# A change to a kernel

A Trainium2 kernel in raw Bass. Each change is traced through the code before it is run; then its result is given, and at the end why.

## The inputs

From the reference program:

~~~python
kernel_name = 'mk_early_fusion_embed_d1_tok_img512_r4_d51876'
~~~

The reference program's inputs, by name, type and shape:

~~~text
x: float32 [64, 96, 96, 3]
x_txt: int32 [64, 32]
L0_tok_conv_w: float32 [16, 16, 15, 128]
L0_tok_conv_b: float32 [128]
L0_tok_gamma: float32 [128]
L0_tok_beta: float32 [128]
L0_tok_dense_w: float32 [128, 128]
L0_tok_dense_b: float32 [128]
L0_txt_bin_embeddings: float32 [51, 128]
L0_txt_w1: float32 [1, 128]
L0_txt_b1: float32 [128]
L0_txt_w2: float32 [128, 128]
L0_txt_b2: float32 [128]
L0_attn_expand: float32 [128, 544]
L0_attn_project: float32 [256, 128]
L0_attn_position_bias_mult: float32 []
L0_ffn_gamma: float32 [128]
L0_ffn_beta: float32 [128]
L0_ffn_Wd: float32 [64, 128, 128]
L0_ffn_spline_bases: float32 [64, 128, 16]
L0_ffn_spline_slopes: float32 [64, 128, 16]
L0_ffn_Wu: float32 [64, 128, 128]
L0_ffn_scale: float32 [64]
~~~

## The kernel

This version passes the check below. Parts that the changes do not touch are left out, as marked.

~~~python
from contextlib import ExitStack
import numpy as np
import concourse.bass as bass
from concourse import mybir
F32 = mybir.dt.float32
BF16 = mybir.dt.bfloat16
I32 = mybir.dt.int32
ALU = mybir.AluOpType
ACT = mybir.ActivationFunctionType
AX = mybir.AxisListType
P = 128
D = 128
B = 64
# ... lines 14 to 17 left out
S_IMG = GRID_W * GRID_W
S_TXT = 32
S = S_IMG + S_TXT
N = B * S
GB = 4
NG = B // GB
GI = GB * S_IMG
HI = GI // 2
GT = GB * S_TXT
GS = GB * S
WIN = PATCH + 2
KCH = 8
KP = (WIN * WIN - 4) * CH // KCH
BINS = 51
NB = BINS - 1
QK = 16
KOFF = 32
E = 64
CL = 8
TPC = E // CL
GRID = 16
T = N // P
TT = 2 * P
NT2 = N // TT
ST = 32
NTILE = -(-(E + (N - E) // ST) // 8) * 8
# ... lines 44 to 51 left out
HUGE = 3.0e38
# ... lines 53 to 55 left out
TOK, SCL = 2 * D, 2 * D + 1
def fixed(g):
    return isinstance(g, int)
def pipelined(eng, n, stages, unroll=2):
    stages = sorted(stages, key=lambda at: -at[0])
    depth = stages[0][0]
    head = -(-(depth + unroll) // unroll) * unroll
    rest = (n - head) // unroll * unroll + head
    def peeled(i):
        for lag, stage in stages:
            if 0 <= i - lag < n:
                stage(i - lag, (i - lag) % unroll)
    for i in range(head):
        peeled(i)
    with eng.Fori(head // unroll, rest // unroll) as turn:
        for u in range(unroll):
            for lag, stage in stages:
                stage(turn * unroll + (u - lag), (u - lag) % unroll)
    for i in range(rest, n + depth):
        peeled(i)
def free_again(eng, sem, g, slots):
    if not fixed(g) or g >= slots:
        eng.wait_ge(sem, g - slots + 1)
# ... lines 79 to 81 left out
def build(nc, t, out):
    with ExitStack() as ctx:
# ... lines 84 to 87 left out
        bank = [ctx.enter_context(nc.psum_tensor(f"bank{i}", [P, 512], F32)) for i in range(8)]
# ... lines 89 to 92 left out
        before = sb("before", [P, P], BF16)
        upto = sb("upto", [E, E], BF16)
        ones_bf = sb("ones_bf", [P, P], BF16)
        tie = sb("tie", [P, E])
        tile_no = sb("tile_no", [E, NTILE])
        rel = sb("rel", [S, S])
        causal = sb("causal", [S, S])
        veil = sb("veil", [S, S])
        mask = sb("mask", [S, S])
        pbm = sb("pbm", [P, 1])
        eps = sb("eps", [P, 3])
        cols = sb("cols", [P, 9])
        w2 = sb("w2", [P, D])
        bins_t = sb("bins_t", [P, NB])
        bins = sb("bins", [BINS, D])
        x_col = sb("x_col", [GT, NG], I32)
        is0 = sb("is0", [GT, NG])
        not0 = sb("not0", [GT, NG])
# ... lines 111 to 113 left out
        project = sb("project", [P, 2, D])
        scale_row = sb("scale_row", [P, E])
        hT = sb("hT", [P, N])
        nxT = sb("nxT", [P, N])
        gates_all = sb("gates_all", [P, T * ROW])
        gate_loc = gates_all[:, 0:N]
# ... lines 120 to 125 stand in the diff
        upto_here = nxT[:, 0:E * T]
        place_of = nxT[:, E * T:2 * E * T]
        big = sb("big", [P, RING * KCH * GI + 5 * KCH * D])
        patches = big[0:KP, 0:RING * KCH * GI].rearrange("p (r k n) -> p r k n", r=RING, k=KCH)
        w5 = big[0:KP, RING * KCH * GI:].rearrange("p (s k) -> p s k", s=5)
        LOOK = 2 * GRID // 2 * SI
        look = big[:, 0:2 * LOOK].rearrange("p (r a k n) -> p r a k n", r=2, a=2, k=GRID // 2)
        s_a = sb("s_a", [P, 2, GS])
        s_b = sb("s_b", [P, 2, GS])
        s_c = sb("s_c", [P, 2, GS])
        s_d = sb("s_d", [P, 2, GS])
        s_e = sb("s_e", [P, 2, GS])
        s_f = sb("s_f", [P, 2, GS])
        s_g = sb("s_g", [P, 2, GS])
        s_v = sb("s_v", [P, 2, GB * D])
        roots = sb("roots", [P, 2, 8])
        recips = sb("recips", [P, 2, 8])
        signs = sb("signs", [P, 2, TT], BF16)
        keys = sb("keys", [P, 2, 2 * E])
        best = sb("best", [P, 2, 2])
        small = sb("small", [P, 2, 8])
# ... lines 147 to 161 left out
        token_no = sb("token_no", [P, T], I32)
# ... lines 163 to 167 left out
        bits = h2T[:, 0:4 * SI].bitcast(I32).rearrange("p (b n) -> p b n", n=SI)
        plus1 = h2T[:, 4 * SI:5 * SI]
        cell_at = h2T[:, 5 * SI:6 * SI]
        below = h2T[:, 6 * SI:7 * SI]
        inside = h2T[:, 7 * SI:8 * SI]
        s_ld = {k: sem(f"ld_{k}") for k in ("const", "text", "image", "attn", "route")}
        s_patch = [sem(f"patch{i}") for i in range(RING)]
        names = """conv_used fold_done fold_step setup_step mask_ready
            hid_ready enc_mm enc_ready sim_mm top_ready exp_ready prob_step prob_ready pt_mm pt_ready
# ... lines 177 to 179 left out
            ctr1_mm ctr1_ready var1_mm root1_ready recip1_ready spread1_mm x1_ready nx1_ready hx_ready
# ... lines 181 to 183 left out
            ctr2_mm ctr2_ready var2_mm root2_ready recip2_ready spread2_mm x2_ready res_ready xf_ready sign_ready
# ... lines 185 to 194 left out
        COLS = dict(w1=0, b1=1, b2=2, conv_b=3, tok_gamma=4, tok_beta=5, dense_b=6, ffn_gamma=7, ffn_beta=8)
        def col(name):
            return cols[:, COLS[name]:COLS[name] + 1]
        def cols_of(g, width):
            return bass.ds(g * width, width)
        sig_buf = wts[:, :, :, 0:D]
# ... lines 201 to 210 stand in the diff
            sp.dma_start(eps[:, :], t["eps"]).then_inc(s_ld["const"], 16)
            sp.dma_start(w5, t["w5"]).then_inc(s_ld["image"], 16)
            sp.dma_start(dense[:, :], t["dense"]).then_inc(s_ld["image"], 16)
            for g in range(NG):
                if g >= RING:
                    sp.wait_ge(s["conv_mm"], g - RING + 1)
                sp.dma_start(patches[:, g % RING], t["patches"][g]).then_inc(s_patch[g % RING], 16)
            for c in range(E // SIG_C):
                if c >= 2:
                    sp.wait_ge(s["sig_red"], c - 1)
                sp.dma_start(sig_buf[:, c % 2],
                             t["packs"][c * SIG_C:(c + 1) * SIG_C, :, 0:D].rearrange("e p h -> p e h")
                             ).then_inc(s_sig[c % 2], 16)
            sp.wait_ge(s["owner_ready"], 1)
            sp.wait_ge(s["sig_red"], E // SIG_C)
            def load_packs(g, par):
                free_again(sp, s["y_mm"], g, WR)
                for j in range(TI):
                    e = sp.value_load(owner[0:1, bass.ds(g * TI + j, 1)], min_val=0, max_val=E - 1)
                    sp.dma_start(wts[:, par, j, :], t["packs"][bass.ds(e, 1)].rearrange("e p w -> (e p) w")
                                 ).then_inc(s_wts[par], 16)
            def load_rows(g, par):
                if fixed(g) and g == 0:
                    sp.wait_ge(s["scattered"], 16 * T)
                if not fixed(g) or g >= WR:
                    sp.wait_ge(s_stored[par], (g - par) * (32 // WR))
                sp.dma_start(rows_in[:, par],
                             slots[bass.ds(g * SI, SI), :].rearrange("(a p) c -> p a c", p=P)
                             ).then_inc(s_rows[par], 16)
            pipelined(sp, NI, [(0, load_packs), (1, load_rows)], unroll=WR)
            for k in range(WR):
                sp.wait_ge(s_stored[k], 32 * len(range(k, NI, WR)))
        @block.gpsimd
        def _(pool):
            pool.memset(blank, 0.0).then_inc(s["zero_set"], 1)
            pool.wait_ge(s["zero_set"], 1)
            pool.memset(blank[:, :, TOK:TOK + 1].bitcast(I32), N).then_inc(s["blank_set"], 1)
            pool.wait_ge(s["blank_set"], 1)
            some = P * 2 * WR
            for c in range(0, SLOTS, some):
                n = min(some, SLOTS - c)
# ... lines 252 to 257 stand in the diff
                pool.tensor_tensor(here, here, s_d[:, par], ALU.add).then_inc(s["hx_ready"], 1)
            pipelined(pool, NG, [(3, add_norm)])
            def add_res(g, par):
                pool.wait_ge(s["x2_ready"], g + 1)
# ... lines 262 to 268 stand in the diff
            pool.wait_ge(s["scale_ready"], NT2)
            pool.wait_ge(s["numbered"], 1)
            for i in range(T):
                pool.indirect_dma_start(slots[:, :], bass.IndirectOffsetOnAxis(ap=slot_i[:, i:i + 1], axis=0),
                                        rows[:, i, :], None).then_inc(s["scattered"], 16)
            def store(g, par):
                pool.wait_ge(s["y_ready"], 2 * g + 2)
                here = rows_out[:, par % 2]
                pool.tensor_tensor(here, here, rows_in[:, par, :, D:2 * D], ALU.add).then_inc(s["row_ready"], 1)
# ... lines 278 to 281 left out
                        out[:, :], bass.IndirectOffsetOnAxis(ap=rows_in[:, par, a, TOK:TOK + 1].bitcast(I32), axis=0),
                        here[:, a, :], None, bounds_check=N - 1, oob_is_err=False).then_inc(s_stored[par], 16)
            pipelined(pool, NI, [(2, store)], unroll=WR)
        @block.scalar
        def _(act):
            for name, dst in (("rel", rel), ("causal", causal), ("veil", veil), ("expand", expand)):
# ... lines 288 to 299 stand in the diff
                act.activation(s_a[:, par, 0:GT], x_txt[:, cols_of(g, GT)], ACT.Relu, bias=col("b1"),
                               scale=col("w1")).then_inc(s["hid_ready"], 1)
            def encoded(g, par):
                act.wait_ge(s["enc_mm"], g + 1)
                free_again(act, s["sim_mm"], g, 2)
                act.activation(s_b[:, par, 0:GT], bank[0][:, 0:GT], ACT.Identity, bias=col("b2")
                               ).then_inc(s["enc_ready"], 1)
# ... lines 307 to 320 stand in the diff
                act.activation(s_a[:, par, 0:GI], bank[0][:, 0:GI], ACT.Identity, bias=col("conv_b")
                               ).then_inc(s["conv_ready"], 1)
            def centred(g, par):
                act.wait_ge(s["ctr_mm"], g + 1)
                free_again(act, s["norm_ready"], g, 2)
                act.activation(s_b[:, par, 0:GI], bank[1][:, 0:GI], ACT.Copy).then_inc(s["ctr_ready"], 1)
                act.activation(s_c[:, par, 0:GI], bank[1][:, 0:GI], ACT.Square).then_inc(s["ctr_ready"], 1)
            def root(g, par):
                act.wait_ge(s["var_mm"], g + 1)
                free_again(act, s["recip_ready"], g, 2)
                act.activation(roots[0:HI, par, 0:2], bank[2][0:HI, 0:2], ACT.Sqrt, bias=eps[0:HI, 0:1]
                               ).then_inc(s["root_ready"], 1)
            def image_out(g, par):
                act.wait_ge(s["dense_mm"], g + 1)
# ... lines 335 to 347 stand in the diff
                free_again(act, s["recip1_ready"], g, 2)
                v = bank[1][0:S, 0:GB]
                act.activation(roots[0:S, par, 0:GB], v, ACT.Sqrt, bias=eps[0:S, 1:2]
                               ).then_inc(s["root1_ready"], 1)
                act.activation(roots[0:S, par, GB:2 * GB], v, ACT.Sqrt, bias=eps[0:S, 2:3], scale=1.0 + EPS
                               ).then_inc(s["root1_ready"], 1)
            pipelined(act, NG, [(0, centred1), (1, root1)])
            def gates(g, par):
                act.wait_ge(s["pre_mm"], g + 1)
                act.activation(gate_loc[:, cols_of(g, GS)], bank[4 + par][:, 0:GS], ACT.Gelu
                               ).then_inc(s["gate_ready"], 1)
                act.activation(gate_v[:, cols_of(g, GS)], bank[6 + par][:, 0:GS], ACT.Gelu
                               ).then_inc(s["gate_ready"], 1)
            pipelined(act, NG, [(0, gates)])
            def q_out(g, par):
                act.wait_ge(s["qk_mm"], g + 1)
                free_again(act, s["s_mm"], g, 2)
                act.activation(s_a[0:QK, par], bank[0][0:QK, 0:GS], ACT.Copy).then_inc(s["q_ready"], 1)
            def v_out(g, par):
                act.wait_ge(s["vt_mm"], g + 1)
                free_again(act, s["av_mm"], g, 2)
                act.activation(s_v[0:S, par], bank[3][0:S, :], ACT.Copy).then_inc(s["v_ready"], 1)
            def soft_exp(g, par):
                act.wait_ge(s["shifted_ready"], g + 1)
                act.activation(s_d[0:S, par], s_d[0:S, par], ACT.Exp).then_inc(s["expd_ready"], 1)
            def p_out(g, par):
                act.wait_ge(s["pp_mm"], g + 1)
                free_again(act, s["av_mm"], g, 2)
                act.activation(s_c[0:S, par], bank[5][0:S, 0:GS], ACT.Copy).then_inc(s["pp_ready"], 1)
            def attended(g, par):
# ... lines 378 to 388 stand in the diff
                free_again(act, s["recip2_ready"], g, 2)
                v = bank[1][:, 0:2]
                act.activation(roots[:, par, 0:2], v, ACT.Sqrt, bias=eps[:, 1:2]).then_inc(s["root2_ready"], 1)
                act.activation(roots[:, par, 2:4], v, ACT.Sqrt, bias=eps[:, 2:3], scale=1.0 + EPS
                               ).then_inc(s["root2_ready"], 1)
            def affine(g, par):
                act.wait_ge(s["x2_ready"], g + 1)
                free_again(act, s["turn_mm"], g, 2)
                act.activation(s_c2[:, par], s_xn[:, par], ACT.Identity, bias=col("ffn_beta"),
                               scale=col("ffn_gamma")).then_inc(s["xf_ready"], 1)
                act.wait_ge(s["xf_ready"], g + 1)
                act.activation(signs[:, par], s_c2[:, par], ACT.Sign).then_inc(s["sign_ready"], 1)
            def turned(g, par):
                act.wait_ge(s["turn_mm"], g + 1)
                pair = rows[:, bass.ds(g * 2, 2), :]
                act.activation(pair[:, :, 0:D], bank[4][:, 0:TT].rearrange("p (i d) -> p i d", d=D), ACT.Copy
                               ).then_inc(s["xf_out"], 1)
                act.activation(pair[:, :, D:2 * D], bank[5][:, 0:TT].rearrange("p (i d) -> p i d", d=D), ACT.Copy
# ... lines 407 to 413 stand in the diff
                act.activation(s_a[:, par % 2, 0:SI], bank[0][:, 0:SI], ACT.Copy).then_inc(s["x3_ready"], 1)
            def cell(g, par):
                act.wait_ge(s["h3_mm"], g + 1)
                free_again(act, s["spline_ready"], g, 2)
                act.activation(s_b[:, par % 2, 0:SI], bank[1][:, 0:SI], ACT.Sigmoid).then_inc(s["cell_ready"], 1)
            def fill(g, par):
                for a in range(2):
                    tab = wts[:, par, :, 2 * D + a * GRID:2 * D + (a + 1) * GRID:2]
                    act.activation(look[:, par % 2, a].rearrange("p k (j n) -> p k j n", n=ST),
                                   spread_to(tab.rearrange("p j k -> p k j"), 3, ST),
                                   ACT.Copy).then_inc(s["fill_ready"], 1)
            def y_out(g, par):
# ... lines 426 to 429 left out
                for a in range(2):
                    act.activation(rows_out[:, par % 2, a], bank[2][:, a * D:(a + 1) * D], ACT.Copy,
                                   scale=rows_in[:, par, a, SCL:SCL + 1]).then_inc(s["y_ready"], 1)
            pipelined(act, NI, [(0, x_out), (0, cell), (0, fill), (2, y_out)], unroll=WR)
        @block.tensor
        def _(pe):
            def mm(o, l, r, start=True, stop=True):
                return pe.matmul(o, l, r, start=start, stop=stop)
            pe.wait_ge(s_ld["text"], 16 * 6)
            pe.wait_ge(s_ld["const"], 16 * 4)
            def encode(g, par):
                pe.wait_ge(s["hid_ready"], g + 1)
                free_again(pe, s["enc_ready"], g, 1)
# ... lines 443 to 450 stand in the diff
                pe.transpose(bank[2][:, 0:GT], s_d[:, par, 0:P], ident[:, :]).then_inc(s["pt_mm"], 1)
            def embed(g, par):
# ... lines 453 to 459 stand in the diff
            pe.wait_ge(s["fold_done"], 1)
            folded = w5[:, 0, :].rearrange("p (k n) -> p k n", k=KCH)
            def conv(g, par):
                r = par % RING
                pe.wait_ge(s_patch[r], (g - par) * (16 // RING) + 16)
                free_again(pe, s["conv_ready"], g, 1)
                for k in range(KCH):
                    last = mm(bank[0][:, 0:GI], folded[:, k, :], patches[:, r, k, :], k == 0, k == KCH - 1)
                last.then_inc(s["conv_mm"], 1)
            def centre_y(g, par):
# ... lines 470 to 472 left out
                mm(bank[1][:, 0:GI], centre[:, :], s_a[:, par % 2, 0:GI]).then_inc(s["ctr_mm"], 1)
            def variance(g, par):
                pe.wait_ge(s["ctr_ready"], 2 * g + 2)
                free_again(pe, s["root_ready"], g, 1)
                for j in range(2):
                    last = mm(bank[2][0:HI, j:j + 1], s_c[:, par % 2, j * HI:(j + 1) * HI], c128[:, 0:1])
                last.then_inc(s["var_mm"], 1)
            def spread(g, par):
                pe.wait_ge(s["recip_ready"], g + 1)
                free_again(pe, s["norm_ready"], g, 1)
                for j in range(2):
                    last = mm(bank[3][:, j * HI:(j + 1) * HI],
                              recips[0:HI, par % 2, j:j + 1].broadcast_to([HI, P]), ident[0:HI, 0:HI])
                last.then_inc(s["spread_mm"], 1)
            def dense_mm(g, par):
                pe.wait_ge(s["norm_ready"], g + 1)
                free_again(pe, s["img_ready"], g, 1)
                mm(bank[4][:, 0:GI], dense[:, :], s_d[:, par % 2, 0:GI]).then_inc(s["dense_mm"], 1)
            pipelined(pe, NG, [(0, conv), (1, centre_y), (2, variance), (3, spread), (4, dense_mm)], unroll=RING)
            pe.wait_ge(s["img_ready"], NG)
            def centre_h(g, par):
                if not fixed(g) or g >= 1:
                    pe.wait_ge(s["ctr1_ready"], 2 * g)
                mm(bank[0][:, 0:GS], centre[:, :], hT[:, cols_of(g, GS)]).then_inc(s["ctr1_mm"], 1)
            def variance1(g, par):
                pe.wait_ge(s["ctr1_ready"], 2 * g + 2)
                if not fixed(g) or g >= 1:
                    pe.wait_ge(s["root1_ready"], 2 * g)
                for j in range(GB):
                    last = mm(bank[1][0:S, j:j + 1], s_c[:, par, j * S:(j + 1) * S], c128[:, 0:1])
# ... lines 503 to 519 stand in the diff
                mm(bank[6 + par][:, 0:GS], expand[:, 3 * P:4 * P], nxT[:, cols_of(g, GS)]
                   ).then_inc(s["pre_mm"], 1)
            pipelined(pe, NG, [(0, gate_mm)])
            pe.wait_ge(s["gate_ready"], 2 * NG)
            def qk_lin(g, par):
                here = nxT[:, cols_of(g, GS)]
                free_again(pe, s["q_ready"], g, 1)
                free_again(pe, s["k_ready"], g, 1)
                mm(bank[0][0:64, 0:GS], expand[:, 4 * P:4 * P + 64], here).then_inc(s["qk_mm"], 1)
                free_again(pe, s["vT_ready"], g, 1)
                mm(bank[1][:, 0:GS], expand[:, 0:P], here)
                mm(bank[2][:, 0:GS], expand[:, P:2 * P], here).then_inc(s["lin_mm"], 1)
            def values_scores(g, par):
                pe.wait_ge(s["vT_ready"], g + 1)
                free_again(pe, s["v_ready"], g, 1)
                for j in range(GB):
                    last = pe.transpose(bank[3][0:S, j * D:(j + 1) * D], s_b[:, par, j * S:(j + 1) * S], ident[:, :])
                last.then_inc(s["vt_mm"], 1)
# ... lines 538 to 541 left out
                for j in range(GB):
                    at = slice(j * S, (j + 1) * S)
                    last = mm(bank[4][0:S, at], s_a[0:QK, par, at], s_f[0:QK, par, at])
                last.then_inc(s["s_mm"], 1)
            def turn_probs(g, par):
                pe.wait_ge(s["p_ready"], g + 1)
                free_again(pe, s["pp_ready"], g, 1)
                for j in range(GB):
                    at = slice(j * S, (j + 1) * S)
                    last = pe.transpose(bank[5][0:S, at], s_g[0:S, par, at], ident[0:S, 0:S])
                last.then_inc(s["pp_mm"], 1)
            def attend(g, par):
# ... lines 554 to 556 left out
                for j in range(GB):
                    at = slice(j * S, (j + 1) * S)
                    last = mm(bank[6][:, at], s_v[0:S, par, j * D:(j + 1) * D], s_c[0:S, par, at])
                last.then_inc(s["av_mm"], 1)
            def project_mm(g, par):
                pe.wait_ge(s["at_ready"], g + 1)
# ... lines 563 to 569 stand in the diff
                if not fixed(g) or g >= 1:
                    pe.wait_ge(s["ctr2_ready"], 2 * g)
                mm(bank[0][:, 0:TT], centre[:, :], h2T[:, cols_of(g, TT)]).then_inc(s["ctr2_mm"], 1)
            def variance2(g, par):
                pe.wait_ge(s["ctr2_ready"], 2 * g + 2)
                if not fixed(g) or g >= 1:
                    pe.wait_ge(s["root2_ready"], 2 * g)
                for j in range(2):
                    last = mm(bank[1][:, j:j + 1], s_c[:, par, j * P:(j + 1) * P], c128[:, 0:1])
                last.then_inc(s["var2_mm"], 1)
            def spread2(g, par):
                pe.wait_ge(s["recip2_ready"], g + 1)
                free_again(pe, s["x2_ready"], g, 1)
                for a in range(2):
                    for j in range(2):
                        last = mm(bank[2 + a][:, j * P:(j + 1) * P],
                                  recips[:, par, 2 * a + j:2 * a + j + 1].broadcast_to([P, P]), ident[:, :])
                last.then_inc(s["spread2_mm"], 1)
            def turn_score(g, par):
# ... lines 589 to 594 left out
                for j in range(2):
                    at = slice(j * P, (j + 1) * P)
                    mm(bank[6][:, j * E:(j + 1) * E], signs[:, par, at], w_cl[:, :], True, False)
                    mm(bank[6][:, j * E:(j + 1) * E], signs[:, par, at], w_tile[:, :], False, True
                       ).then_inc(s["score_mm"], 1)
                for j in range(2):
                    at = slice(j * P, (j + 1) * P)
# ... lines 602 to 608 stand in the diff
            pe.wait_ge(s["route_dve"], 3)
            mm(bank[1][:, 0:E], ntile[:, 1:2].broadcast_to([E, P]), before[0:E, 0:E], True, False)
            mm(bank[1][:, 0:E], before[:, :], cnt[:, :], False, True)
            mm(bank[2][0:E, 0:1], upto[:, :], ntile[:, 0:1]).then_inc(s["route_mm"], 1)
            pe.wait_ge(s["route_dve"], 5)
            mm(bank[3][:, 0:NTILE], ones_bf[0:E, :], started[:, :]).then_inc(s["route_mm"], 1)
            pe.wait_ge(s["res_out"], NT2)
            def turn_rows(g, par):
                pe.wait_ge(s_rows[par], (g - par) * (16 // WR) + 16)
                free_again(pe, s["x3_ready"], g, 1)
                for a in range(2):
                    last = pe.transpose(bank[0][:, a * P:(a + 1) * P], rows_in[:, par, a, 0:D], ident[:, :])
                last.then_inc(s["turn3_mm"], 1)
            def down(g, par):
# ... lines 623 to 625 left out
                for j in range(TI):
                    at = slice(j * ST, (j + 1) * ST)
                    last = mm(bank[1][:, at], wts[:, par, j, 0:D], s_a[:, par % 2, at])
                last.then_inc(s["h3_mm"], 1)
            def up(g, par):
                pe.wait_ge(s["spline_ready"], g + 1)
                if not fixed(g) or g >= 1:
                    pe.wait_ge(s["y_ready"], 2 * g)
                for j in range(TI):
                    a, q = j // 4, j % 4
                    last = mm(bank[2][q * ST:(q + 1) * ST, a * D:(a + 1) * D],
                              s_c[:, par % 2, j * ST:(j + 1) * ST], wts[:, par, j, D:2 * D])
                last.then_inc(s["y_mm"], 1)
# ... lines 639 to 657 stand in the diff
                free_again(dve, s["pt_mm"], g, 2)
                dve.reciprocal(small[:, par, 2:3], small[:, par, 1:2]).then_inc(s["prob_step"], 1)
                dve.tensor_copy(s_d[:, par, 0:1], is0[:, bass.ds(g, 1)]).then_inc(s["prob_step"], 1)
                dve.tensor_copy(small[:, par, 3:4], not0[:, bass.ds(g, 1)]).then_inc(s["prob_step"], 1)
                dve.wait_ge(s["prob_step"], 3 * g + 3)
                dve.tensor_scalar(s_d[:, par, 1:BINS], s_c[:, par, 0:NB], small[:, par, 2:3],
                                  small[:, par, 3:4], ALU.mult, ALU.mult).then_inc(s["prob_ready"], 1)
            def p_out(g, par):
# ... lines 666 to 672 stand in the diff
                    dve.wait_ge(s["fold_step"], k - 1)
                dve.tensor_tensor(w5[:, 0, :], w5[:, 0, :], w5[:, k, :], ALU.add
                                  ).then_inc(s["fold_step"] if k < 4 else s["fold_done"], 1)
# ... lines 676 to 681 stand in the diff
                dve.reciprocal(recips[0:HI, par, 0:2], roots[0:HI, par, 0:2]).then_inc(s["recip_ready"], 1)
            def norm(g, par):
                dve.wait_ge(s["spread_mm"], g + 1)
                dve.wait_ge(s["ctr_ready"], 2 * g + 2)
                free_again(dve, s["dense_mm"], g, 2)
                dve.scalar_tensor_tensor(out=s_d[:, par, 0:GI], in0=s_b[:, par, 0:GI], scalar=col("tok_gamma"),
                                         in1=bank[3][:, 0:GI], op0=ALU.mult, op1=ALU.mult
                                         ).then_inc(s["norm_ready"], 1)
            pipelined(dve, NG, [(2, recip), (3, norm)])
            dve_sig = sig_sum[:, :]
            for c in range(E // SIG_C):
                dve.wait_ge(s_sig[c % 2], 16 * (c // 2 + 1))
                dve.tensor_reduce(dve_sig[:, c * SIG_C:(c + 1) * SIG_C], sig_buf[:, c % 2], AX.X, ALU.add
                                  ).then_inc(s["sig_red"], 1)
            dve.wait_ge(s["sig_red"], E // SIG_C)
            def sign_of(dst, src, scratch):
                n = sign_of.n
                dve.tensor_scalar(scratch, src, 0.0, None, ALU.is_lt).then_inc(s["sig_step"], 1)
                dve.tensor_scalar(dst, src, 0.0, None, ALU.is_gt).then_inc(s["sig_step"], 1)
                dve.wait_ge(s["sig_step"], n + 2)
                dve.tensor_tensor(dst, dst, scratch, ALU.subtract).then_inc(s["sig_step"], 1)
# ... lines 703 to 707 left out
            dve.tensor_reduce(sig_clsum[:, :], sig_tile[:, :].rearrange("p (c j) -> p c j", j=TPC), AX.X,
                              ALU.add).then_inc(s["sig_step"], 1)
            dve.wait_ge(s["sig_step"], 4)
            sign_of(sig_cl[:, :], sig_clsum[:, :], scr[:, 0:CL])
            dve.tensor_scalar(w_tile[:, :], sig_tile[:, :], float(TPC), None, ALU.mult).then_inc(s["sig_step"], 1)
            dve.tensor_scalar(w_cl[:, :].rearrange("p (c j) -> p c j", j=TPC),
                              spread_to(sig_cl[:, :], 2, TPC), CL * 4096.0, None, ALU.mult
                              ).then_inc(s["sig_ready"], 1)
            dve.wait_ge(s["sig_ready"], 1)
            def recip1(g, par):
                dve.wait_ge(s["root1_ready"], 2 * g + 2)
                free_again(dve, s["spread1_mm"], g, 2)
                dve.reciprocal(recips[0:S, par, :], roots[0:S, par, :]).then_inc(s["recip1_ready"], 1)
            def norm1(g, par):
# ... lines 722 to 731 stand in the diff
                free_again(dve, s["s_mm"], g, 2)
                dve.tensor_copy(s_f[0:QK, par], bank[0][KOFF:KOFF + QK, 0:GS]).then_inc(s["k_ready"], 1)
                dve.wait_ge(s["lin_mm"], g + 1)
                loc = gate_loc[:, cols_of(g, GS)]
                dve.tensor_tensor(loc, loc, bank[1][:, 0:GS], ALU.mult).then_inc(s["loc_ready"], 1)
                free_again(dve, s["vt_mm"], g, 2)
                dve.tensor_tensor(s_b[:, par], gate_v[:, cols_of(g, GS)], bank[2][:, 0:GS], ALU.mult
                                  ).then_inc(s["vT_ready"], 1)
            def shifted(g, par):
                dve.wait_ge(s["s_mm"], g + 1)
                x = s_d[0:S, par].rearrange("p (b k) -> p b k", k=S)
                free_again(dve, s["p_ready"], g, 2)
                dve.scalar_tensor_tensor(out=x, in0=bank[4][0:S, 0:GS].rearrange("p (b k) -> p b k", k=S),
                                         scalar=float(QK) ** -0.5,
                                         in1=spread_to(mask[:, :], 1, GB),
                                         op0=ALU.mult, op1=ALU.add).then_inc(s["soft_step"], 1)
                dve.wait_ge(s["soft_step"], 2 * g + 1)
                dve.tensor_reduce(small[0:S, par, 0:GB], x, AX.X, ALU.max).then_inc(s["soft_step"], 1)
                dve.wait_ge(s["soft_step"], 2 * g + 2)
                dve.tensor_tensor(x, x, spread_to(small[0:S, par, 0:GB], 2, S), ALU.subtract
                                  ).then_inc(s["shifted_ready"], 1)
            def normalised(g, par):
                dve.wait_ge(s["expd_ready"], g + 1)
                x = s_d[0:S, par].rearrange("p (b k) -> p b k", k=S)
                dve.tensor_reduce(small[0:S, par, 4:8], x, AX.X, ALU.add).then_inc(s["sum_step"], 1)
                dve.wait_ge(s["sum_step"], 2 * g + 1)
                dve.reciprocal(small[0:S, par, 4:8], small[0:S, par, 4:8]).then_inc(s["sum_step"], 1)
                dve.wait_ge(s["sum_step"], 2 * g + 2)
                free_again(dve, s["pp_mm"], g, 2)
                dve.tensor_tensor(s_g[0:S, par].rearrange("p (b k) -> p b k", k=S), x,
                                  spread_to(small[0:S, par, 4:8], 2, S), ALU.mult
                                  ).then_inc(s["p_ready"], 1)
            def add_out(g, par):
                dve.wait_ge(s["out_mm"], g + 1)
# ... lines 766 to 772 stand in the diff
                dve.reciprocal(recips[:, par, 0:4], roots[:, par, 0:4]).then_inc(s["recip2_ready"], 1)
            def norm2(g, par):
# ... lines 775 to 783 stand in the diff
                key = keys[:, par].rearrange("p (i e) -> p i e", e=E)
                dve.tensor_tensor(key, bank[6][:, 0:2 * E].rearrange("p (i e) -> p i e", e=E),
                                  spread_to(tie[:, :], 1, 2), ALU.add).then_inc(s["key_step"], 1)
                dve.wait_ge(s["key_step"], 2 * g + 1)
                dve.tensor_reduce(best[:, par], key, AX.X, ALU.max).then_inc(s["key_step"], 1)
                dve.wait_ge(s["key_step"], 2 * g + 2)
                dve.tensor_tensor(onehot[:, :, bass.ds(g * 2, 2)].rearrange("p e i -> p i e"), key,
                                  spread_to(best[:, par], 2, E), ALU.is_equal).then_inc(s["choice_ready"], 1)
                dve.wait_ge(s["choice_ready"], g + 1)
                mine = scaled[:, par].rearrange("p (i e) -> p i e", e=E)
                dve.tensor_tensor(mine, onehot[:, :, bass.ds(g * 2, 2)].rearrange("p e i -> p i e"),
                                  spread_to(scale_row[:, :], 1, 2), ALU.mult).then_inc(s["scale_step"], 1)
                dve.wait_ge(s["scale_step"], g + 1)
# ... lines 797 to 803 stand in the diff
            flat = hT[:, 0:E * T]
            dve.tensor_tensor_scan(upto_here, flat, flat, 0.0, ALU.add, ALU.max).then_inc(s["scan_ready"], 1)
            dve.wait_ge(s["route_mm"], 1)
            dve.tensor_scalar(tot_i[:, 0:1], bank[0][0:E, 0:1], float(ST - 1), None, ALU.add
                              ).then_inc(s["route_dve"], 1)
# ... lines 809 to 813 left out
            dve.tensor_scalar(ntile[:, 1:2], tot_i[:, 1:2], float(ST), None, ALU.mult).then_inc(s["route_dve"], 1)
# ... lines 815 to 817 left out
            dve.tensor_scalar(started[:, :], tile_no[:, :], ends[:, 0:1], None, ALU.is_ge
# ... lines 819 to 826 left out
            dve.tensor_tensor(by_expert(place_of), by_expert(upto_here), spread_to(base[:, :], 2, T), ALU.add
                              ).then_inc(s["place_step"], 1)
            dve.wait_ge(s["place_step"], 3)
            dve.tensor_tensor(weighed, place_of, flat, ALU.mult).then_inc(s["place_step"], 1)
            dve.wait_ge(s["place_step"], 4)
            dve.tensor_reduce(slot_f[:, :], by_expert(weighed).rearrange("p e i -> p i e"), AX.X, ALU.add
                              ).then_inc(s["place_step"], 1)
            dve.wait_ge(s["place_step"], 5)
            dve.tensor_scalar(slot_i[:, :], slot_f[:, :], -1.0, None, ALU.add).then_inc(s["slots_ready"], 1)
# ... lines 836 to 844 left out
            def spline(g, par):
                dve.wait_ge(s["fill_ready"], 2 * g + 2)
                dve.wait_ge(s["cell_ready"], g + 1)
                x, table, half = s_b[:, par % 2, 0:SI], look[:, par % 2], par % 2
                dve.tensor_scalar(plus1, x, 1.0, 2.0 - 2.0 ** -23, ALU.add, ALU.min).then_inc(s["look_step"], 1)
# ... lines 850 to 857 left out
                for a in range(2):
                    tab = wts[:, par, :, 2 * D + a * GRID + 1:2 * D + (a + 1) * GRID:2]
                    last = dve.copy_predicated(
# ... lines 861 to 863 left out
                last.then_inc(s["look_step"], 1)
# ... lines 865 to 872 left out
                dve.scalar_tensor_tensor(out=inside, in0=table[:, 1, 0], scalar=-float(GRID), in1=below,
                                         op0=ALU.mult, op1=ALU.mult).then_inc(s["look_step"], 1)
                dve.wait_ge(s["look_step"], steps * g + 4 + LEVELS)
                free_again(dve, s["y_mm"], g, 2)
                dve.tensor_tensor(s_c[:, half, 0:SI], table[:, 0, 0], inside, ALU.add
                                  ).then_inc(s["spline_ready"], 1)
            pipelined(dve, NI, [(1, spline)], unroll=WR)
def _layout(x, x_txt, L0_tok_conv_w, L0_tok_conv_b, L0_tok_gamma, L0_tok_beta, L0_tok_dense_w, L0_tok_dense_b,
# ... lines 881 to 889 left out
    win = win.transpose(0, 4, 1, 2, 3).reshape(KCH, KP, NG, GI)
# ... lines 891 to 897 left out
    bins = a(L0_txt_bin_embeddings)
# ... lines 899 to 907 left out
    at = np.arange(S)
    e = np.arange(E)
    bf = mybir.dt.np(BF16)
    return dict(
        patches=patches, w5=w5, w2=a(L0_txt_w2), bins=bins, bins_t=bins[1:].T, cols=np.stack([a(v) for v in vectors], 1),
        x_row=a(x_txt).reshape(B * S_TXT), x_col=a(x_txt).reshape(NG, GT).T, dense=a(L0_tok_dense_w),
        expand=expand, project=a(L0_attn_project).reshape(2, P, D).transpose(1, 0, 2),
        pbm=a(L0_attn_position_bias_mult).reshape(1), scale=a(L0_ffn_scale), packs=packs,
# ... lines 916 to 919 left out
        rel=(at[None, :] - at[:, None]).astype(np.float32),
        causal=(at[None, :] <= at[:, None]).astype(np.float32),
        veil=np.where(at[None, :] <= at[:, None], 0.0, -HUGE).astype(np.float32),
        before=np.triu(np.ones((P, P)), 1).astype(bf), upto=np.triu(np.ones((E, E))).astype(bf),
        ones_bf=np.ones((P, P)).astype(bf),
        tie=np.tile(((CL - 1 - e // TPC) * 4096 + (TPC - 1 - e % TPC)).astype(np.float32), (P, 1)),
        token_no=np.arange(N, dtype=np.int32).reshape(T, P).T,
        tile_no=np.tile(np.arange(NTILE, dtype=np.float32), (E, 1)),
    )
def kernel(**inputs):
# ... lines 930 to 938 left out
    return r.results[0]["out"].reshape(B, S, D)
~~~

## The check

Each version is built for the chip and then run in the instruction-level simulator with its race detector on. The run must end, and the outputs must be finite and agree with the reference within bounds. A version can fail by a data race, a semaphore race, a deadlock, NaN or inf, wrong values, a read of memory that it has not written, or a refusal by the build. The simulator fills memory that was never written with NaN and refuses most reads of bytes that still belong to an earlier tile.

## Change 1, to the kernel above

~~~diff
--- before.py
+++ after.py
@@ -120,6 +120,8 @@
         gate_v = gates_all[:, N:2 * N]
         h2T = sb("h2T", [P, N])
         x_txt = h2T[:, 0:B * S_TXT].bitcast(I32)
+        ctr1 = h2T
+        ctr2 = nxT
         rows = gates_all[:, :].rearrange("p (i c) -> p i c", c=ROW)
         onehot = hT[:, 0:E * T].rearrange("p (e i) -> p e i", i=T)
         weighed = hT[:, E * T:2 * E * T]
@@ -201,10 +203,9 @@
         block = ctx.enter_context(nc.Block())
         @block.sync
         def _(sp):
-            for name, dst in (("w2", w2), ("bins_t", bins_t), ("bins", bins), ("cols", cols)):
+            sp.dma_start(x_txt[:, :], t["x_row"].partition_broadcast(P)).then_inc(s_ld["text"], 16)
+            for name, dst in (("cols", cols), ("w2", w2), ("bins_t", bins_t), ("x_col", x_col), ("bins", bins)):
                 sp.dma_start(dst[:, :], t[name]).then_inc(s_ld["text"], 16)
-            sp.dma_start(x_txt[:, :], t["x_row"].partition_broadcast(P)).then_inc(s_ld["text"], 16)
-            sp.dma_start(x_col[:, :], t["x_col"]).then_inc(s_ld["text"], 16)
             sp.dma_start(ident[:, :], t["ident"]).then_inc(s_ld["const"], 16)
             sp.dma_start(centre[:, :], t["centre"]).then_inc(s_ld["const"], 16)
             sp.dma_start(c128[:, :], t["c128"]).then_inc(s_ld["const"], 16)
@@ -252,6 +253,10 @@
                 pool.dma_start(slots[c:c + n, :].rearrange("(p a) c -> p a c", p=P),
                                blank[:, 0:n // P, :]).then_inc(s["zero_filled"], 16)
             n_zero = -(-SLOTS // some)
+            for name, dst in (("before", before), ("upto", upto), ("ones_bf", ones_bf), ("tie", tie),
+                              ("tile_no", tile_no), ("token_no", token_no)):
+                pool.dma_start(dst[:, :], t[name]).then_inc(s_ld["route"], 16)
+            pool.dma_start(scale_row[:, :], t["scale"].partition_broadcast(P)).then_inc(s_ld["route"], 16)
             def add_norm(g, par):
                 pool.wait_ge(s["x1_ready"], g + 1)
                 here = hT[:, cols_of(g, GS)]
@@ -262,7 +267,7 @@
                 free_again(pool, s["turn_mm"], g, 2)
                 pool.tensor_tensor(s_e[:, par, 0:TT], h2T[:, cols_of(g, TT)], s_d[:, par, 0:TT],
                                    ALU.add).then_inc(s["res_ready"], 1)
-            pipelined(pool, NT2, [(2, add_res)])
+            pipelined(pool, NT2, [(4, add_res)])
             pool.wait_ge(s["zero_filled"], 16 * n_zero)
             pool.wait_ge(s["slots_ready"], 1)
             pool.wait_ge(s["res_out"], NT2)
@@ -288,12 +293,6 @@
                 act.dma_start(dst[:, :], t[name]).then_inc(s_ld["attn"], 16)
             act.dma_start(project[:, :, :], t["project"]).then_inc(s_ld["attn"], 16)
             act.dma_start(pbm[:, :], t["pbm"].partition_broadcast(P)).then_inc(s_ld["attn"], 16)
-            for name, dst in (("before", before), ("upto", upto), ("ones_bf", ones_bf), ("tie", tie),
-                              ("tile_no", tile_no), ("token_no", token_no)):
-                act.dma_start(dst[:, :], t[name]).then_inc(s_ld["route"], 16)
-            act.dma_start(scale_row[:, :], t["scale"].partition_broadcast(P)).then_inc(s_ld["route"], 16)
-            act.wait_ge(s_ld["attn"], 16 * 6)
-            act.activation(mask[:, :], rel[:, :], ACT.Sigmoid, bias=pbm[0:S, :]).then_inc(s["mask_ready"], 1)
             act.wait_ge(s_ld["text"], 16 * 6)
             def hidden(g, par):
                 free_again(act, s["enc_mm"], g, 2)
@@ -307,14 +306,14 @@
             def exps(g, par):
                 act.wait_ge(s["top_ready"], g + 1)
                 free_again(act, s["prob_ready"], g, 2)
-                act.activation(s_c[:, par, 0:NB], bank[1][:, 0:NB], ACT.Exp, bias=small[:, par, 0:1],
+                act.activation(s_c[:, par, 0:NB], bank[4 + par][:, 0:NB], ACT.Exp, bias=small[:, par, 0:1],
                                accum_out=small[:, par, 1:2]).then_inc(s["exp_ready"], 1)
             def embedded(g, par):
                 act.wait_ge(s["emb_mm"], g + 1)
                 act.activation(hT[:, cols_of(g, GS)].rearrange("p (b s) -> p b s", s=S)[:, :, S_IMG:S],
                                bank[3][:, 0:GT].rearrange("p (b s) -> p b s", s=S_TXT), ACT.Copy
                                ).then_inc(s["emb_ready"], 1)
-            pipelined(act, NG, [(0, hidden), (0, encoded), (1, exps), (3, embedded)])
+            pipelined(act, NG, [(0, hidden), (1, encoded), (3, exps), (5, embedded)])
             def conv_out(g, par):
                 act.wait_ge(s["conv_mm"], g + 1)
                 free_again(act, s["ctr_mm"], g, 2)
@@ -335,13 +334,15 @@
                 act.activation(hT[:, cols_of(g, GS)].rearrange("p (b s) -> p b s", s=S)[:, :, 0:S_IMG],
                                bank[4][:, 0:GI].rearrange("p (b s) -> p b s", s=S_IMG), ACT.Identity,
                                bias=dense_bias[:, 0:1]).then_inc(s["img_ready"], 1)
+            act.wait_ge(s_ld["attn"], 16 * 6)
+            act.activation(mask[:, :], rel[:, :], ACT.Sigmoid, bias=pbm[0:S, :]).then_inc(s["mask_ready"], 1)
             act.wait_ge(s["bias_ready"], 1)
             act.wait_ge(s_ld["const"], 16 * 4)
             pipelined(act, NG, [(0, conv_out), (1, centred), (2, root), (4, image_out)])
             def centred1(g, par):
                 act.wait_ge(s["ctr1_mm"], g + 1)
-                free_again(act, s["nx1_ready"], g, 2)
-                act.activation(s_b[:, par], bank[0][:, 0:GS], ACT.Copy).then_inc(s["ctr1_ready"], 1)
+                act.activation(ctr1[:, cols_of(g, GS)], bank[0][:, 0:GS], ACT.Copy).then_inc(s["ctr1_ready"], 1)
+                free_again(act, s["var1_mm"], g, 2)
                 act.activation(s_c[:, par], bank[0][:, 0:GS], ACT.Square).then_inc(s["ctr1_ready"], 1)
             def root1(g, par):
                 act.wait_ge(s["var1_mm"], g + 1)
@@ -378,11 +379,11 @@
                 act.wait_ge(s["av_mm"], g + 1)
                 free_again(act, s["out_mm"], g, 2)
                 act.activation(s_e[:, par], bank[6][:, 0:GS], ACT.Copy).then_inc(s["at_ready"], 1)
-            pipelined(act, NG, [(0, q_out), (1, soft_exp), (2, v_out), (3, p_out), (4, attended)])
+            pipelined(act, NG, [(0, q_out), (2, soft_exp), (3, v_out), (4, p_out), (5, attended)])
             def centred2(g, par):
                 act.wait_ge(s["ctr2_mm"], g + 1)
-                free_again(act, s["x2_ready"], g, 2)
-                act.activation(s_b[:, par, 0:TT], bank[0][:, 0:TT], ACT.Copy).then_inc(s["ctr2_ready"], 1)
+                act.activation(ctr2[:, cols_of(g, TT)], bank[0][:, 0:TT], ACT.Copy).then_inc(s["ctr2_ready"], 1)
+                free_again(act, s["var2_mm"], g, 2)
                 act.activation(s_c[:, par, 0:TT], bank[0][:, 0:TT], ACT.Square).then_inc(s["ctr2_ready"], 1)
             def root2(g, par):
                 act.wait_ge(s["var2_mm"], g + 1)
@@ -407,7 +408,7 @@
                                ).then_inc(s["res_out"], 1)
             s_xn = s_v[:, :, 0:TT]
             s_c2 = s_a[:, :, 0:TT]
-            pipelined(act, NT2, [(0, centred2), (1, root2), (2, affine), (3, turned)])
+            pipelined(act, NT2, [(0, centred2), (1, root2), (4, affine), (6, turned)])
             def x_out(g, par):
                 act.wait_ge(s["turn3_mm"], g + 1)
                 free_again(act, s["h3_mm"], g, 2)
@@ -443,8 +444,8 @@
                 mm(bank[0][:, 0:GT], w2[:, :], s_a[:, par, 0:GT]).then_inc(s["enc_mm"], 1)
             def similar(g, par):
                 pe.wait_ge(s["enc_ready"], g + 1)
-                free_again(pe, s["exp_ready"], g, 1)
-                mm(bank[1][:, 0:NB], s_b[:, par, 0:GT], bins_t[:, :]).then_inc(s["sim_mm"], 1)
+                free_again(pe, s["exp_ready"], g, 2)
+                mm(bank[4 + par][:, 0:NB], s_b[:, par, 0:GT], bins_t[:, :]).then_inc(s["sim_mm"], 1)
             def turn_p(g, par):
                 pe.wait_ge(s["prob_ready"], g + 1)
                 free_again(pe, s["pt_ready"], g, 1)
@@ -453,7 +454,7 @@
                 pe.wait_ge(s["pt_ready"], g + 1)
                 free_again(pe, s["emb_ready"], g, 1)
                 mm(bank[3][:, 0:GT], bins[:, :], s_e[0:BINS, par, 0:GT]).then_inc(s["emb_mm"], 1)
-            pipelined(pe, NG, [(0, encode), (1, similar), (2, turn_p), (3, embed)])
+            pipelined(pe, NG, [(0, encode), (2, similar), (4, turn_p), (5, embed)])
             pe.wait_ge(s_ld["image"], 32)
             pe.wait_ge(s["emb_ready"], NG)
             mm(bank[7][:, 0:1], dense[:, :], col("tok_beta")).then_inc(s["bias_mm"], 1)
@@ -503,17 +504,17 @@
                 last.then_inc(s["var1_mm"], 1)
             def spread1(g, par):
                 pe.wait_ge(s["recip1_ready"], g + 1)
-                free_again(pe, s["nx1_ready"], g, 1)
+                free_again(pe, s["nx1_ready"], g, 2)
                 for a in range(2):
                     for j in range(GB):
-                        last = mm(bank[2 + a][:, j * S:(j + 1) * S],
+                        last = mm(bank[2 + 2 * par + a][:, j * S:(j + 1) * S],
                                   recips[0:S, par, a * GB + j:a * GB + j + 1].broadcast_to([S, P]),
                                   ident[0:S, 0:S])
                 last.then_inc(s["spread1_mm"], 1)
-            pipelined(pe, NG, [(0, centre_h), (1, variance1), (2, spread1)])
+            pipelined(pe, NG, [(0, centre_h), (1, variance1), (3, spread1)])
             pe.wait_ge(s_ld["attn"], 16 * 6)
+            pe.wait_ge(s["nx1_ready"], NG)
             def gate_mm(g, par):
-                pe.wait_ge(s["nx1_ready"], g + 1)
                 if not fixed(g) or g >= 2:
                     pe.wait_ge(s["gate_ready"], 2 * g - 2)
                 mm(bank[4 + par][:, 0:GS], expand[:, 2 * P:3 * P], nxT[:, cols_of(g, GS)])
@@ -563,7 +564,7 @@
                 free_again(pe, s["h2_ready"], g, 1)
                 mm(bank[7][:, 0:GS], project[:, 0, :], gate_loc[:, cols_of(g, GS)], True, False)
                 mm(bank[7][:, 0:GS], project[:, 1, :], s_e[:, par], False, True).then_inc(s["out_mm"], 1)
-            pipelined(pe, NG, [(0, qk_lin), (1, values_scores), (3, turn_probs), (4, attend), (5, project_mm)])
+            pipelined(pe, NG, [(0, qk_lin), (2, values_scores), (4, turn_probs), (5, attend), (6, project_mm)])
             pe.wait_ge(s["h2_ready"], NG)
             pe.wait_ge(s["sig_ready"], 1)
             def centre_2(g, par):
@@ -602,7 +603,7 @@
                     pe.transpose(bank[4][:, at], s_a[:, par, at], ident[:, :])
                     last = pe.transpose(bank[5][:, at], s_e[:, par, at], ident[:, :])
                 last.then_inc(s["turn_mm"], 1)
-            pipelined(pe, NT2, [(0, centre_2), (1, variance2), (2, spread2), (3, turn_score)])
+            pipelined(pe, NT2, [(0, centre_2), (1, variance2), (3, spread2), (5, turn_score)])
             pe.wait_ge(s["cnt_ready"], 1)
             pe.wait_ge(s_ld["route"], 16 * 7)
             mm(bank[0][0:E, 0:1], cnt[:, :], ones_bf[:, 0:1]).then_inc(s["route_mm"], 1)
@@ -639,19 +640,15 @@
             pipelined(pe, NI, [(0, turn_rows), (0, down), (2, up)], unroll=WR)
         @block.vector
         def _(dve):
-            dve.wait_ge(s["mask_ready"], 1)
-            dve.tensor_tensor(mask[:, :], mask[:, :], causal[:, :], ALU.mult).then_inc(s["setup_step"], 1)
-            dve.wait_ge(s["setup_step"], 1)
-            dve.tensor_tensor(mask[:, :], mask[:, :], veil[:, :], ALU.add).then_inc(s["setup_step"], 1)
             dve.wait_ge(s_ld["text"], 16 * 6)
             dve.tensor_scalar(is0[:, :], x_col[:, :], 0.0, None, ALU.is_equal).then_inc(s["setup_step"], 1)
             dve.tensor_scalar(not0[:, :], x_col[:, :], 0.0, None, ALU.not_equal).then_inc(s["setup_step"], 1)
-            dve.wait_ge(s["setup_step"], 4)
+            dve.wait_ge(s["setup_step"], 2)
             dve.memset(s_d[:, :, BINS:P], 0.0).then_inc(s["setup_step"], 1)
-            dve.wait_ge(s["setup_step"], 5)
+            dve.wait_ge(s["setup_step"], 3)
             def top(g, par):
                 dve.wait_ge(s["sim_mm"], g + 1)
-                dve.tensor_reduce(small[:, par, 0:1], bank[1][:, 0:NB], AX.X, ALU.max, negate=True
+                dve.tensor_reduce(small[:, par, 0:1], bank[4 + par][:, 0:NB], AX.X, ALU.max, negate=True
                                   ).then_inc(s["top_ready"], 1)
             def probs(g, par):
                 dve.wait_ge(s["exp_ready"], g + 1)
@@ -666,7 +663,7 @@
                 dve.wait_ge(s["pt_mm"], g + 1)
                 free_again(dve, s["emb_mm"], g, 2)
                 dve.tensor_copy(s_e[0:BINS, par, 0:GT], bank[2][0:BINS, 0:GT]).then_inc(s["pt_ready"], 1)
-            pipelined(dve, NG, [(1, top), (1, probs), (2, p_out)])
+            pipelined(dve, NG, [(2, top), (3, probs), (4, p_out)])
             dve.wait_ge(s_ld["image"], 32)
             for k in range(1, 5):
                 if k > 1:
@@ -676,6 +673,10 @@
             dve.wait_ge(s["bias_mm"], 1)
             dve.tensor_tensor(dense_bias[:, :], bank[7][:, 0:1], col("dense_b"), ALU.add
                               ).then_inc(s["bias_ready"], 1)
+            dve.wait_ge(s["mask_ready"], 1)
+            dve.tensor_tensor(mask[:, :], mask[:, :], causal[:, :], ALU.mult).then_inc(s["setup_step"], 1)
+            dve.wait_ge(s["setup_step"], 4)
+            dve.tensor_tensor(mask[:, :], mask[:, :], veil[:, :], ALU.add).then_inc(s["setup_step"], 1)
             def recip(g, par):
                 dve.wait_ge(s["root_ready"], g + 1)
                 free_again(dve, s["spread_mm"], g, 2)
@@ -722,10 +723,10 @@
                 dve.wait_ge(s["spread1_mm"], g + 1)
                 dve.wait_ge(s["ctr1_ready"], 2 * g + 2)
                 free_again(dve, s["hx_ready"], g, 2)
-                dve.tensor_tensor(s_d[:, par], s_b[:, par], bank[2][:, 0:GS], ALU.mult).then_inc(s["x1_ready"], 1)
-                dve.tensor_tensor(nxT[:, cols_of(g, GS)], s_b[:, par], bank[3][:, 0:GS], ALU.mult
+                dve.tensor_tensor(s_d[:, par], ctr1[:, cols_of(g, GS)], bank[2 + 2 * par][:, 0:GS], ALU.mult).then_inc(s["x1_ready"], 1)
+                dve.tensor_tensor(nxT[:, cols_of(g, GS)], ctr1[:, cols_of(g, GS)], bank[3 + 2 * par][:, 0:GS], ALU.mult
                                   ).then_inc(s["nx1_ready"], 1)
-            pipelined(dve, NG, [(1, recip1), (2, norm1)])
+            pipelined(dve, NG, [(1, recip1), (3, norm1)])
             dve.wait_ge(s["hx_ready"], NG)
             def kv(g, par):
                 dve.wait_ge(s["qk_mm"], g + 1)
@@ -766,7 +767,7 @@
                 dve.wait_ge(s["hx_ready"], g + 1)
                 dve.tensor_tensor(h2T[:, cols_of(g, GS)], hT[:, cols_of(g, GS)], bank[7][:, 0:GS], ALU.add
                                   ).then_inc(s["h2_ready"], 1)
-            pipelined(dve, NG, [(0, kv), (1, shifted), (2, normalised), (5, add_out)])
+            pipelined(dve, NG, [(0, kv), (2, shifted), (3, normalised), (6, add_out)])
             def recip2(g, par):
                 dve.wait_ge(s["root2_ready"], 2 * g + 2)
                 free_again(dve, s["spread2_mm"], g, 2)
@@ -775,9 +776,9 @@
                 dve.wait_ge(s["spread2_mm"], g + 1)
                 dve.wait_ge(s["ctr2_ready"], 2 * g + 2)
                 free_again(dve, s["res_ready"], g, 2)
-                dve.tensor_tensor(s_d[:, par, 0:TT], s_b[:, par, 0:TT], bank[2][:, 0:TT], ALU.mult)
+                dve.tensor_tensor(s_d[:, par, 0:TT], ctr2[:, cols_of(g, TT)], bank[2][:, 0:TT], ALU.mult)
                 free_again(dve, s["xf_ready"], g, 2)
-                dve.tensor_tensor(s_v[:, par, 0:TT], s_b[:, par, 0:TT], bank[3][:, 0:TT], ALU.mult
+                dve.tensor_tensor(s_v[:, par, 0:TT], ctr2[:, cols_of(g, TT)], bank[3][:, 0:TT], ALU.mult
                                   ).then_inc(s["x2_ready"], 1)
             def choose(g, par):
                 dve.wait_ge(s["score_mm"], 2 * g + 2)
@@ -797,7 +798,7 @@
                 dve.tensor_reduce(rows[:, bass.ds(g * 2, 2), SCL], mine, AX.X, ALU.add).then_inc(s["scale_ready"], 1)
             dve.wait_ge(s_ld["route"], 16 * 7)
             dve.tensor_copy(rows[:, :, TOK].bitcast(I32), token_no[:, :]).then_inc(s["numbered"], 1)
-            pipelined(dve, NT2, [(1, recip2), (2, norm2), (3, choose)])
+            pipelined(dve, NT2, [(1, recip2), (3, norm2), (6, choose)])
             dve.wait_ge(s["choice_ready"], NT2)
             with nc.allow_low_precision("counts up to T are exact in bfloat16"):
                 dve.tensor_reduce(cnt[:, :], onehot, AX.X, ALU.add).then_inc(s["cnt_ready"], 1)
~~~

### Trace

1. The hunks in order.
- Names: `ctr1 = h2T`, `ctr2 = nxT`.
- Sync queue: the six `text` loads are reordered, with `x_txt` first.
- Pool: seven `route` loads arrive from the ACT queue; `add_res` lag 2 to 4.
- ACT: `route` loads leave; the `mask` Sigmoid moves after the text phase; `exps` reads `bank[4 + par]`; text lags 0,1,3,5.
- ACT `centred1`/`centred2`: Copy goes to `ctr1`/`ctr2`; `s_c` is guarded by `var1_mm`/`var2_mm`. Attention lags 0,2,3,4,5; second norm 0,1,4,6.
- PE: `similar` uses `bank[4 + par]`, two slots; `spread1` uses banks 2 to 5, two slots; `nx1_ready` waited once at NG; new lags.
- DVE: mask work moves behind `bias_ready`; `setup_step` thresholds 2, 3, 4; `top`, `norm1`, `norm2` read the new places; new lags.

2. Load counts. Text: `x_txt`, `cols`, `w2`, `bins_t`, `x_col`, `bins` are six, matching `16 * 6`. Route: six names plus `scale_row` are seven, matching `16 * 7`. Attn keeps rel, causal, veil, expand, project, pbm: six. Every waiter asks for the full total, so no partial DMA count is trusted. The route tiles use their own dtypes (`before`, `upto`, `ones_bf` come from `.astype(bf)`, `token_no` from int32), so Pool issue adds no cast; a Pool-issued plain load is legal anyway. Readers on PE and DVE wait for `s_ld["route"]` first.

3. `setup_step`. `is0` and `not0` give 2, met by the wait at 2; memset gives 3, met by the wait at 3; the mask multiply gives 4, met by the wait at 4; the veil add gives 5. No wait can be met by another increment, since each later increment is issued after the earlier wait. `is0` and `not0` are read only after 3.

4. The veil add is now followed by no wait at 5. Can `shifted` read a stale `mask`? The Trainium skill calls a VectorE read-after-write without a semaphore unsafe for the next op, cured by an intervening op. Between the two lie sixteen `recip`/`norm` trips and `dve.wait_ge(s["sig_red"], E // SIG_C)`, which waits for completions of later VectorE instructions on a strict FIFO engine. The add has finished by then. `causal` and `veil` are loaded because `mask_ready` follows ACT's wait on attn.

5. Does the moved mask close a cycle? ACT signals `mask_ready`, then waits `bias_ready`; DVE signals `bias_ready`, then waits `mask_ready`. ACT's signal depends only on attn loads and the finished text phase. No cycle.

6. Text phase. Trip i: PE runs embed(i-5), turn_p(i-4), similar(i-2), encode(i); ACT embedded(i-5), exps(i-3), encoded(i-1), hidden(i); DVE p_out(i-4), probs(i-3), top(i-2). At i=8: similar(6) needs `enc_ready` 7 from encoded(6), ACT trip 7, and `exp_ready` 5 from exps(4), trip 7. encoded(7) in ACT trip 8 needs `sim_mm` 6, similar(5) in PE trip 7. exps(5) needs top(5), DVE trip 7, and `prob_ready` 4, probs(3) in trip 6. probs(5) needs exps(5), same trip, whose own needs are older. embed(3) needs p_out(3), trip 7. Every edge points to an older trip or an earlier stage.

7. Can top(g) overwrite `small[:, par, 0:1]` before exps(g-2) reads it? top(g) waits `sim_mm` g+1, and similar(g) waited `exp_ready` g-1, which is exps(g-2). The accumulator column is protected by `free_again(act, s["prob_ready"], g, 2)`. The same wait chain frees `bank[4 + par]`: DVE's read precedes `top_ready`, ACT's precedes `exp_ready`. Dense later writes bank 4 after PE's `emb_ready` NG, which follows all exps.

8. `ctr1` over `h2T`. `x_txt` occupies its first columns, read by ACT's own `hidden`, whose consumers finished before `emb_ready` NG. No printed conv-phase line touches `h2T`. `add_out` writes it later on DVE after `hx_ready` NG, with norm1's reads older on that engine and followed by `nx1_ready`, which PE waited for before producing any `qk_mm`. Is an unwritten column read? centred1 writes `cols_of(g, GS)`, and norm1 waits `ctr1_ready` 2g+2 for the same columns.

9. `s_c` in centred1: reuse of g-2 needs variance1(g-2), which `var1_mm` g-1 gives. For g=0,1 the conv `variance` reads are behind `ctr1_mm` on PE, whose matmuls complete in order. PE variance1(g) waits both `ctr1_ready` increments.

10. Banks in the first norm. par 0 takes banks 2, 3; par 1 takes 4, 5. spread1(g) waits `nx1_ready` g-1, norm1(g-2), the previous user of that pair; the increment sits on the second read, behind the first on the FIFO. Bank 4 from conv was read by image_out, closed by `img_ready` NG. gate_mm writes banks 4 to 7 after `pe.wait_ge(s["nx1_ready"], NG)`, so removing the per-group wait loses nothing. Trip i=7: spread1(4) needs recip1(4), DVE trip 5, and norm1(2), trip 5; recip1(6) needs spread1(4), PE trip 7, first there. centred1(7) needs variance1(5), PE trip 6. No cycle.

11. Attention at i=10. PE: project(4), attend(5), turn(6), values_scores(8), qk(10). values_scores(8) needs v_out(7), ACT trip 10. v_out(7) follows attended(5) and p_out(6), fed by attend(5) and turn(6), which PE issued earlier in trip 10; its `av_mm` 6 is attend(5) too. q_out(10) needs `s_mm` 9, values_scores(8). normalised(7) needs soft_exp(7), trip 9. shifted(8) needs `p_ready` 7, normalised(6), trip 9. kv(10) needs `s_mm` and `vt_mm` 9, both earlier in PE trip 10. project(4) needs attended(4) and add_out(3), older trips. Progress holds; each two-slot tile keeps its guard. Some waits in values_scores and attend are in left-out lines.

12. `ctr2` over `nxT`. centred2 writes after `ctr2_mm`, and PE's `qk_lin` reads of `nxT` are earlier on PE. `upto_here` and `place_of` reuse `nxT` in the scan and after, on DVE, behind all norm2 reads. TT columns times NT2 cover N exactly.

13. Second norm at i=10. PE: turn_score(5), spread2(7), variance2(9), centre_2(10). spread2(7) needs recip2(7), DVE trip 8, and norm2(6), trip 9. norm2(7) needs `res_ready` 6, add_res(5), which needs `turn_mm` 4, turn_score(3) in trip 8; and `xf_ready` 6, affine(5), ACT trip 9. affine(6) needs norm2(6) and `turn_mm` 5, turn_score(4), trip 9. turn_score(5) takes affine(5), trip 9, with turned(4) and choose(4) leading their own trip 10, fed by turn_score(4). recip2(9) needs spread2(7), earlier in PE trip 10. The deepest lag, 6, gives head 8, so first loop groups are 2 and indices stay nonnegative; the peeled tail drains the rest. Pool's lone `add_res` keeps the same order at any lag.

14. Later uses. `s_b` and `s_c` in the expert phase have older readers only. `norm1`/`norm2` take one PSUM input each, which is legal. SBUF does not grow.

15. Weighing: the riskiest new access is the `ctr1` Copy into `h2T` beside the spread into banks 4 and 5; `ctr1_ready` 2g+2 and the `nx1_ready` waits close both. Nothing found fails, with unseen waits the remaining doubt. The forecast is a pass.

Verdict before the run: it passes the check (chance of passing: 88 in 100).

### Result

The version passed the check.

## Why change 1 passed

A near version failed with a data race:

~~~text
PsumBankConflict: PSUM bank conflict (core 0): DVE READ(bank4) and the earlier PE WRITE(bank4) both use PSUM bank 4, partitions 0-31, and nothing orders them: the earlier instruction is PE instruction #498 and engine DVE is only synchronized with PE instructions through #497.
Prior Instruction I-3854 :  PE Matmult wait:S[nx1_ready]>=1 out=[dt.float32@bank4_set:[[512, 128], [1, 272]]] in=[dt.float32@nxT_set:[[4352, 128], [1, 272]], dt.float32@expand_set+256:[[576, 128], [1, 128]]] start_tensor_calc=True stop_tensor_calc=True tile_size=(128, 128) tile_position=(0, 0) 
[cut]
~~~

From that version to this one:

~~~diff
--- before.py
+++ after.py
@@ -514,6 +514,6 @@
             pipelined(pe, NG, [(0, centre_h), (1, variance1), (3, spread1)])
             pe.wait_ge(s_ld["attn"], 16 * 6)
+            pe.wait_ge(s["nx1_ready"], NG)
             def gate_mm(g, par):
-                pe.wait_ge(s["nx1_ready"], g + 1)
                 if not fixed(g) or g >= 2:
                     pe.wait_ge(s["gate_ready"], 2 * g - 2)
~~~

The place most easily broken is bank 4 at the hand-over between two PE loops. `bank[2 + 2 * par + a]` puts odd groups' spreads in banks 4 and 5, and `gate_mm` writes `bank[4 + par]`.

The last spread, group 15, waits `nx1_ready` only for 14, so `norm1` of group 15 may still have bank 4 to read when that loop ends. The new `pe.wait_ge(s["nx1_ready"], NG)` holds PE until all 16 `norm1` groups have signalled; the signal sits on the second multiply, behind the bank 4 read on VectorE's FIFO.

The near version had `pe.wait_ge(s["nx1_ready"], g + 1)` inside `gate_mm`, so the first gate matmul waited for 1. The message shows exactly that: a Matmult into `bank4` with `wait:S[nx1_ready]>=1`, unordered with a VectorE read of bank 4. VectorE was synchronized through PE #497, one short of #498; the read is likely `norm1` of group 15, #497 being its last spread.

The kernel before the change was safe with the per-group wait because its spreads stayed in banks 2 and 3. The deciding rule, from the message and the Trainium skill's PSUM page: two engines' accesses to one bank and quadrant need an order.

The trace in hindsight. The forecast was right. Step 10 decided it: it set banks "4, 5" for odd groups against the gate banks and named the wait at NG, the line whose absence raced in the near run. Recounted, `free_again` with two slots gives g - 1, so 14 for group 15, and NG is 16.



Steps 11 and 13 rest partly on left-out waits: step 11 says so for `values_scores` and `attend`, while step 13 takes `turn_score`'s wait on `affine` without saying that its opening lines are left out. The pass settles those doubts for the simulator only; the `mask` timing of step 4 on a chip is not run.

To carry over. When a PSUM tile is double-buffered into further banks, check the next phase's first write to those banks: its wait must cover the last group's reads, not just the group whose data it consumes.
